# A change to a kernel

A Trainium2 kernel in raw Bass. Each change is traced through the code before it is run; then its result is given, and at the end why.

## The inputs

From the reference program:

~~~python
kernel_name = 'mk_decoder_preln_d2_seqx_r4_7cd703'
~~~

The reference program's inputs, by name, type and shape:

~~~text
x: float32 [16, 100, 256]
ctx_1024: float32 [16, 361, 256]
mask_BxSxS2_bk1: bool [16, 100, 361]
L0_attn_w_in: float32 [128, 256]
L0_attn_w_out: float32 [256, 128]
L0_attn_w_gate: float32 [256, 256]
L0_attn_b_gate: float32 [256]
L0_attn_log_decay: float32 [64]
L0_attn_frequency: float32 [64]
L0_attn_coupling: float32 [4, 16, 16]
L0_attn_w_mlp1: float32 [1024, 256]
L0_attn_b_mlp1: float32 [1024]
L0_attn_w_mlp2: float32 [256, 1024]
L0_attn_b_mlp2: float32 [256]
L0_attn_ln1_g: float32 [256]
L0_attn_ln1_b: float32 [256]
L0_attn_ln2_g: float32 [256]
L0_attn_ln2_b: float32 [256]
L0_xattn_Wq: float32 [256, 256]
L0_xattn_bq: float32 [256]
L0_xattn_Wk: float32 [256, 256]
L0_xattn_bk: float32 [256]
L0_xattn_Wv: float32 [256, 256]
L0_xattn_bv: float32 [256]
L0_xattn_Wo: float32 [256, 256]
L0_xattn_bo: float32 [256]
L0_ffn_group_centroids: float32 [8, 256]
L0_ffn_expert_centroids: float32 [32, 256]
L0_ffn_bias: float32 [32]
L0_ffn_wg: float32 [32, 256, 512]
L0_ffn_wu: float32 [32, 256, 512]
L0_ffn_wd: float32 [32, 512, 256]
L0_ffn_sg: float32 [256, 512]
L0_ffn_su: float32 [256, 512]
L0_ffn_sd: float32 [512, 256]
L1_attn_Wq: float32 [256, 256]
L1_attn_bq: float32 [256]
L1_attn_Wk: float32 [256, 256]
L1_attn_bk: float32 [256]
L1_attn_Wv: float32 [256, 256]
L1_attn_bv: float32 [256]
L1_attn_Wo: float32 [256, 256]
L1_attn_bo: float32 [256]
L1_xattn_Wq: float32 [256, 256]
L1_xattn_bq: float32 [256]
L1_xattn_Wk: float32 [256, 256]
L1_xattn_bk: float32 [256]
L1_xattn_Wv: float32 [256, 256]
L1_xattn_bv: float32 [256]
L1_xattn_Wo: float32 [256, 256]
L1_xattn_bo: float32 [256]
L1_ffn_gate_w: float32 [8, 256]
L1_ffn_gate_b: float32 [8]
L1_ffn_expert_bias: float32 [8]
L1_ffn_w1: float32 [8, 256, 1024]
L1_ffn_b1: float32 [8, 1024]
L1_ffn_w2: float32 [8, 1024, 256]
L1_ffn_b2: float32 [8, 256]
~~~

## The kernel

This version passes the check below. Parts that the changes do not touch are left out, as marked.

~~~python
from contextlib import contextmanager
import numpy as np
import concourse.bass as bass
from concourse import mybir
from concourse.alu_op_type import AluOpType as ALU
F32 = mybir.dt.float32
BF16 = mybir.dt.bfloat16
I32 = mybir.dt.int32
U32 = mybir.dt.uint32
U8 = mybir.dt.uint8
ACT = mybir.ActivationFunctionType
AX = mybir.AxisListType
P = 128
B, T, D = 16, 100, 256
G = 4
# ... lines 16 to 18 left out
H, DH = 16, 16
# ... lines 20 to 66 left out
BWIDTHS = [("ident_b", P), ("tile_diag", G * T), ("head_sel", H), ("before", T), ("ones_b", T)]
# ... lines 68 to 76 left out
SHIFT_ROW = 6 * DH
# ... lines 78 to 177 left out
    before = np.zeros((P, T), np.float32)
    before[:T] = (t[:, None] < t[None, :])
    c = {"ident_b": np.eye(P), "tile_diag": big.reshape(P, -1), "head_sel": head_sel,
         "before": before, "ones_b": np.ones((P, T))}
# ... lines 182 to 200 left out
        self.ins = ins
# ... lines 202 to 246 left out
    def sem(name):
        made.append(nc.alloc_semaphore(f"{label}_{name}"))
        return made[-1]
    def sbuf(name, shape, dt=F32):
        cm = nc.sbuf_tensor(f"{label}_{name}", shape, dt)
        cms.append(cm)
        return cm.__enter__()
# ... lines 254 to 277 left out
        NC_ = E0 + NGRP
# ... lines 279 to 369 left out
        v_norm = [sem(f"v_norm{k}") for k in range(3)]
        pe_xt = sem("pe_xt")
# ... lines 372 to 381 left out
        v_out = sem("v_out")
# ... lines 383 to 409 left out
        bank = [psum(f"bank{k}", [P, 512]) for k in range(8)]
# ... lines 411 to 413 left out
        def earlier(engine, semaphore, n, per=1):
            if not (isinstance(n, int) and n == 1):
                engine.wait_ge(semaphore, n * per - per)
        def wait_unit(engine, semaphore, n, u, back=0):
# ... lines 418 to 717 left out
def stage_queries(prog, layer):
# ... lines 719 to 723 left out
    NK = len(KINDS)
    STORED = (KD * len(Q_PARTS) * 16, KD * 16)
    with stage(nc, f"queries{layer}") as (sem, sbuf, psum):
        x_in, v_stat, g_rstd, v_norm = sem("x_in"), sem("v_stat"), sem("g_rstd"), sem("v_norm")
        v_link, v_apart = [sem(f"v_link{k}") for k in range(2)], sem("v_apart")
        pe_xt, a_xt, v_xt = sem("pe_xt"), sem("a_xt"), sem("v_xt")
# ... lines 730 to 749 left out
        bank = [psum(f"bank{k}", [P, 512]) for k in range(8)]
        def banks_of(kind, rot, m):
            return bank[(2 + 4 * kind + 2 * rot + m) % 8][:, 0:GT]
        def earlier(engine, semaphore, n, per=1):
# ... lines 754 to 924 left out
def stage_attention(prog, layer):
# ... lines 926 to 928 left out
    NK = (S2, T, S2)[layer]
    x_dram, out_dram = prog.x[(1, 3, 4)[layer]], prog.x[(2, 4, 5)[layer]]
    v_src = prog.xn_t if layer == 1 else prog.ins["ctx_t"]
    NKT = -(-NK // P)
    KEYS = [(k * P, min(P, NK - k * P)) for k in range(NKT)]
# ... lines 934 to 937 left out
    HB = min(512 // NK, 4)
    NU = H // (2 * HB)
    NQ = H // G
    NPU = NQ * NKT
    HH = H // 2
    at_unit = {-(-(u + 1) * (NPU - (NKT > 1)) // NU) - 1: u for u in range(NU)}
    if NKT > 1:
        LAST_AV, SHIFT_B, ROWS, TURN, OUT, SHIFT_A = 1, 2, 3, 5, 7, 9
        av_at = {3 * g + 4: g for g in range(NQ - 1)}
    else:
        LAST_AV, SHIFT_B, ROWS, TURN, OUT, SHIFT_A = 0, 0, 1, 2, 3, 3
        av_at = {g + 1: g for g in range(NQ - 1)}
    with stage(nc, f"attn{layer}") as (sem, sbuf, psum):
        def pair(label):
            return [sem(f"{label}{s}") for s in range(2)]
# ... lines 953 to 955 left out
        pe_score, v_max = pair("pe_score"), pair("v_max")
        v_split = [pair(f"v_split{h}_") for h in range(2)]
        pe_shift = [pair(f"pe_shift{h}_") for h in range(2)]
        a_shift = [pair(f"a_shift{h}_") for h in range(2)]
        pe_val, v_val = pair("pe_val"), pair("v_val")
# ... lines 961 to 963 left out
        pe_rows, v_rows, pe_turn, v_turn, pe_out, v_out = (
            pair(n) for n in ("pe_rows", "v_rows", "pe_turn", "v_turn", "pe_out", "v_out"))
# ... lines 966 to 977 left out
        val = [sbuf(f"val{s}", [P, NKT, H, 2 * DH]) for s in range(2)]
        prob = sbuf("prob", [P, 2, NKT, GT])
        nmax = [sbuf(f"nmax{s}", [T, H]) for s in range(2)]
        split = [[sbuf(f"split{h}_{s}", [T, 2, H], BF16) for s in range(2)] for h in range(2)]
# ... lines 982 to 989 left out
        ps_score = psum("ps_score", [P, 4, 512])
        ps_prob = [psum(f"ps_prob{k}", [P, 512]) for k in range(2)]
        ps_acc = psum("ps_acc", [P, 512])
        ps_misc = psum("ps_misc", [P, 512])
        ident, ident_b = prog.w("ident"), prog.c("ident_b")
# ... lines 995 to 1073 left out
                def score_unit(s, n, u, n_cur):
                    if u == 0 or u == NU // 2:
                        pe.wait_ge(half_in[2 * u // NU][s], n * (16 + 16 * len(K_PARTS)))
                    if u >= 2:
                        pe.wait_ge(v_max[s], n * NU - NU + u - 1)
                    elif n_cur is not None:
                        pe.wait_ge(v_val[1 - s], n_cur)
                    for j in range(2):
                        for hh in range(HB):
                            h = (u * 2 + j) * HB + hh
                            out = ps_score[0:WIDE_Q, (u % 2) * 2 + j, hh * NK:(hh + 1) * NK]
                            at_q, at_k = h % HH * T, h % HH * NK
                            ins = nc.tensor.matmul(out, q_sb[s][0:SHIFT_ROW, h // HH, at_q:at_q + WIDE_Q],
                                                   k_sb[s][0:SHIFT_ROW, h // HH, at_k:at_k + NK],
                                                   start=True, stop=True)
                    ins.then_inc(pe_score[s], 1)
                def values(s, n):
                    pe.wait_ge(src_in[s], n * 16)
                    for t, (at, rows_) in enumerate(KEYS):
                        if t % 2 == 0:
                            pe.wait_ge(v_max[s], n * NU - (1 if len(KEYS) > 2 and t < 2 else 0))
                        for k in range(KD):
                            ins = nc.tensor.matmul(ps_score[0:rows_, t, 0:D], src[s][:, k, at:at + rows_],
                                                   prog.w(f"{name}_wv", KD)[:, k, :], start=(k == 0), stop=(k == KD - 1))
                        ins.then_inc(pe_val[s], 1)
                def shift_rows(s, n, h):
                    pe.wait_ge(v_split[h][s], n)
                    nc.tensor.transpose(ps_misc[:].bitcast(BF16)[SHIFT_ROW:P, 0:T],
                                        split[h][s][:].rearrange("t a h -> t (a h)"), ident_b[0:T, 0:T]
                                        ).then_inc(pe_shift[h][s], 1)
# ... lines 1104 to 1203 left out
                def shift_rows(s, n, h):
                    act.wait_ge(pe_shift[h][s], n)
                    nc.scalar.copy(by_head(q_sb[s], h, T)[SHIFT_ROW:P],
                                   ps_misc[:].bitcast(BF16)[SHIFT_ROW:P, 0:T].unsqueeze(1).broadcast_to([32, HH, T])
                                   ).then_inc(a_shift[h][s], 1)
# ... lines 1209 to 1259 left out
                def split_shift(s, n, h):
                    here = nmax[s][:, h * HH:(h + 1) * HH]
                    ve.wait_ge(v_max[s], n * NU - NU + (h + 1) * NU // 2)
                    nc.vector.tensor_copy(split[h][s][:, 0, h * HH:(h + 1) * HH], here).then_inc(v_link[2 + h][s], 1)
                    ve.wait_ge(v_link[2 + h][s], n)
                    nc.vector.tensor_tensor(split[h][s][:, 1, h * HH:(h + 1) * HH], here,
                                            split[h][s][:, 0, h * HH:(h + 1) * HH], ALU.subtract
                                            ).then_inc(v_split[h][s], 1)
                def values(s, n):
                    for t, (_, rows_) in enumerate(KEYS):
                        ve.wait_ge(pe_val[s], n * NKT - (NKT - 1 - t))
                        ins = nc.vector.tensor_tensor(
                            val[s][0:rows_, t, :, 0:DH], ps_score[0:rows_, t, 0:D].rearrange("p (h d) -> p h d", h=H),
                            prog.w(f"{name}_bv_row")[0:rows_].rearrange("p (h d) -> p h d", h=H), ALU.add)
                    ins.then_inc(v_val[s], 1)
# ... lines 1275 to 1353 left out
def stage_self(prog):
    nc = prog.nc
    NQ = H // G
    HH = H // 2
    NU = NQ
# ... lines 1359 to 1370 left out
    SCORE_AT = {0: (0,), 1: (1, 2), 2: (3,)}
    AV_AT = {1: 0, 2: 1, 3: 2}
    LAST_AV, ROWS, TURN, OUT, SHIFT, VALUES = 0, 1, 2, 3, 3, 3
# ... lines 1374 to 1389 left out
    with stage(nc, "self") as (sem, sbuf, psum):
        def pair(label):
            return [sem(f"{label}{s}") for s in range(2)]
# ... lines 1393 to 1396 left out
        v_stats, v_mean, v_var, g_rstd, v_norm = (sem(n) for n in ("v_stats", "v_mean", "v_var", "g_rstd", "v_norm"))
# ... lines 1398 to 1404 left out
        g_base, pe_score, v_max, v_coarse, v_split, pe_shift, a_shift = (
            sem(n) for n in ("g_base", "pe_score", "v_max", "v_coarse", "v_split", "pe_shift", "a_shift"))
        pe_val, a_val, pe_prob, a_prob, pe_av, a_acc = (
            sem(n) for n in ("pe_val", "a_val", "pe_prob", "a_prob", "pe_av", "a_acc"))
        pe_rows, v_den, v_rows, pe_turn, a_turn, pe_out, v_out = (
# ... lines 1410 to 1434 left out
        val = [sbuf(f"val{s}", [P, H, 2 * DH]) for s in range(2)]
        prob = sbuf("prob", [P, 2, GT])
        nmax = [sbuf(f"nmax{s}", [T, H]) for s in range(2)]
        split = [sbuf(f"split{s}", [T, 2, H], BF16) for s in range(2)]
# ... lines 1439 to 1444 left out
        ps_score = [psum(f"ps_score{k}", [P, 512]) for k in range(2)]
        ps_prob = [psum(f"ps_prob{k}", [P, 512]) for k in range(2)]
        ps_acc = psum("ps_acc", [P, 512])
        ps_misc = psum("ps_misc", [P, 512])
        ring = [psum(f"ring{k}", [P, 512]) for k in range(2)]
        ident, ident_b = prog.w("ident"), prog.c("ident_b")
# ... lines 1451 to 1458 left out
        def here(b):
# ... lines 1460 to 1462 left out
        with nc.Block() as block:
# ... lines 1464 to 1511 left out
            def _(pe):
# ... lines 1513 to 1545 left out
                def score_unit(b, u):
# ... lines 1547 to 1561 left out
                def shift_rows(b):
                    pe.wait_ge(v_split, b + 1)
                    nc.tensor.transpose(ps_score[1][:].bitcast(BF16)[SHIFT_ROW:P, 0:T],
                                        split[b % 2][:].rearrange("t a h -> t (a h)"), ident_b[0:T, 0:T]
                                        ).then_inc(pe_shift, 1)
                def values(b):
                    pe.wait_ge(v_max, b * NU + NU - 1)
                    for k in range(KD):
                        ins = nc.tensor.matmul(ps_score[0][0:T, 0:D], xt[b // G % 2][:, k, b % G * T:(b % G + 1) * T],
                                               prog.w("s_wv", KD)[:, k, :], start=(k == 0), stop=(k == KD - 1))
                    ins.then_inc(pe_val, 1)
# ... lines 1573 to 1659 left out
            def _(act):
# ... lines 1661 to 1670 left out
                def shift_rows(b):
                    s, cols = here(b)
                    act.wait_ge(pe_shift, b + 1)
                    for h in range(2):
                        nc.scalar.copy(q_sb[s][SHIFT_ROW:P, h, :, cols],
                                       ps_score[1][:].bitcast(BF16)[SHIFT_ROW:P, 0:T].unsqueeze(1).broadcast_to([32, HH, T])
                                       ).then_inc(a_shift, 1)
                def values(b):
                    act.wait_ge(pe_val, b + 1)
                    nc.scalar.copy(val[b % 2][0:T, :, 0:DH], ps_score[0][0:T, 0:D].rearrange("p (h d) -> p h d", h=H)
                                   ).then_inc(a_val, 1)
# ... lines 1682 to 1744 left out
            def _(ve):
# ... lines 1746 to 1783 left out
                def score_unit(b, u):
                    ve.wait_ge(pe_score, b * NU + u + 1)
                    nc.vector.tensor_reduce(nmax[b % 2][:, u * G:(u + 1) * G],
                                            ps_score[u % 2][0:T, 0:GT].rearrange("p (h n) -> p h n", h=G), AX.X, ALU.max,
                                            negate=True).then_inc(v_max, 1)
                def split_shift(b):
                    ve.wait_ge(v_max, (b + 1) * NU)
                    nc.vector.tensor_copy(split[b % 2][:, 0, :], nmax[b % 2][:]).then_inc(v_coarse, 1)
                    ve.wait_ge(v_coarse, b + 1)
                    nc.vector.tensor_tensor(split[b % 2][:, 1, :], nmax[b % 2][:], split[b % 2][:, 0, :], ALU.subtract
                                            ).then_inc(v_split, 1)
                def to_rows(b):
                    ve.wait_ge(pe_rows, b + 1)
                    heads = ps_misc[0:T, :].rearrange("p (h d) -> p h d", h=H)
                    nc.vector.reciprocal(rden[:], heads[:, :, DH]).then_inc(v_den, 1)
# ... lines 1799 to 1801 left out
                def project(b):
                    ve.wait_ge(g_base, b + 1)
                    ve.wait_ge(pe_out, b + 1)
                    nc.vector.tensor_tensor(prog.x2[:, b, :], ps_misc[0:T, 0:D], base[b % 2][:], ALU.add
                                            ).then_inc(v_out, 1)
                    ve.wait_ge(v_out, b + 1)
# ... lines 1808 to 1814 left out
                def normalise4(b):
# ... lines 1816 to 1818 left out
                    nc.vector.tensor_scalar(xh4[:, b % G, :], prog.x2[:, b, :], mv4[:, b % 2, 0:1], rstd4[:, b % 2:b % 2 + 1],
                                            ALU.subtract, ALU.mult).then_inc(v_norm4, 1)
# ... lines 1821 to 1866 left out
            def _(g):
                def root(m):
                    g.wait_ge(v_var, m + 1)
                    if m > 0:
                        g.wait_ge(v_norm, G * m)
# ... lines 1872 to 1880 left out
                def set_base(b):
                    if b >= 2:
                        g.wait_ge(v_out, b - 1)
# ... lines 1884 to 1896 left out
def stage_cross_experts(prog):
    nc = prog.nc
    KEYS = [(at, min(P, S2 - at)) for at in range(0, S2, P)]
    NKT = len(KEYS)
    HH = H // 2
    NU = HH
    NQ = H // G
    NPU = NQ * NKT
# ... lines 1905 to 1914 stand in the diff
        for m in range(NG - 1):
            at = (b - (G * m + G + 1)) * NPU + k - LOGITS - 1
            if at in ROUTE_AT and ROUTE_AT.index(at) != POS_PART:
                return m, ROUTE_AT.index(at)
        return None
    def counted_group(b):
        return (b - (G + 3)) // G if b >= G + 3 and (b - (G + 3)) % G == 0 else None
    with stage(nc, "cross0") as (sem, sbuf, psum):
        def pair(label):
            return [sem(f"{label}{s}") for s in range(2)]
# ... lines 1925 to 1931 stand in the diff
            sem(n) for n in ("pe_rows", "v_den", "v_rows", "pe_turn", "a_turn", "pe_out", "v_out"))
        consts_set, heads_set = sem("consts_set"), sem("heads_set")
# ... lines 1934 to 1941 stand in the diff
        zero_set, zeroed, scattered = sem("zero_set"), sem("zeroed"), sem("scattered")
        pe_up, a_up, v_up, pe_down, v_shared, shared_stored = (
# ... lines 1944 to 1946 left out
        w_in = [pair(f"w_in{k}_") for k in range(3)]
        rows_in, pe_turned, v_turned = pair("rows_in"), pair("pe_turned"), pair("v_turned")
# ... lines 1949 to 1951 left out
        pe_sum, a_out, added = pair("pe_sum"), pair("a_out"), sem("added")
# ... lines 1953 to 1955 left out
        xin = [sbuf(f"xin{s}", [T, D]) for s in range(2)]
        base = [sbuf(f"base{s}", [T, D]) for s in range(2)]
# ... lines 1958 to 1964 stand in the diff
        turned = sbuf("turned", [P, KD, T])
        bias_wide = sbuf("bias_wide", [P, KD, T])
# ... lines 1967 to 1971 left out
        xf = sbuf("xf", [T, 2, D])
        sq = sbuf("sq", [T, D])
        length = sbuf("length", [T, 3, 2])
        sc = sbuf("sc", [T, G, NC_])
# ... lines 1976 to 2019 left out
        up = [home(prob_flat, s * NUP * CAP, [NUP, CAP]) for s in range(2)]
        ps_score = psum("ps_score", [P, 4, 512])
# ... lines 2022 to 2028 stand in the diff
        LOGIT_COLS, POS_COLS = 256, 384
        def by_head(tile, h, n):
            return tile[:, h, 0:HH * n].rearrange("p (h n) -> p h n", h=HH)
        def earlier(engine, semaphore, n, per=1):
# ... lines 2033 to 2036 left out
        with nc.Block() as block:
            @block.sync
            def _(sp):
# ... lines 2040 to 2052 left out
                def store_rows(c):
                    sp.wait_ge(v_norm, c + 1)
                    sp.dma_start(prog.ln_rows[c * T:(c + 1) * T], xf[:, c % 2, :]).then_inc(rows_stored[c % 2], 16)
# ... lines 2056 to 2069 left out
                for b in range(B):
                    if b + 2 < B:
                        sp.wait_ge(pe_val, NKT * (b + 1))
# ... lines 2073 to 2075 left out
                        sp.wait_ge(pe_prob, NPU * b + NPU // 2)
# ... lines 2077 to 2079 left out
                    if b + 2 < B:
                        sp.wait_ge(pe_prob, NPU * (b + 1))
# ... lines 2082 to 2087 left out
                sp.wait_ge(pe_prob, NPU * (B - 1))
# ... lines 2089 to 2110 left out
            def _(pe):
                def score_unit(b, u):
                    s, h2 = b % 2, u * 2 // NU
                    if u % (NU // 2) == 0:
# ... lines 2115 to 2122 stand in the diff
                        ins = nc.tensor.matmul(ps_score[:, (u % 2) * 2 + j, 0:S2],
                                               q_sb[s][0:SHIFT_ROW, h2, at_q:at_q + P],
                                               k_sb[s][0:SHIFT_ROW, h2, at_k:at_k + S2], start=True, stop=True)
                    ins.then_inc(pe_score, 1)
                def values(b):
                    s = b % 2
                    pe.wait_ge(src_in[s], 16 * (b // 2 + 1))
                    for t, (at, rows_) in enumerate(KEYS):
                        if t == 0:
                            pe.wait_ge(v_max, NU * b + NU - 1)
                        if t == 2:
                            pe.wait_ge(v_max, NU * b + NU)
                        for k in range(KD):
# ... lines 2136 to 2151 stand in the diff
                        h = q4 * G + j
                        at_q, at_k = h % HH * T, h % HH * S2 + at
                        ins = nc.tensor.matmul(ps_prob[k % 2][:, j * T:(j + 1) * T],
# ... lines 2155 to 2157 left out
                def weigh_values(b, q4):
                    if q4 == 0:
                        pe.wait_ge(a_val, NKT * (b + 1))
                        if b > 0:
                            pe.wait_ge(a_acc, b)
                    for t, (_, rows_) in enumerate(KEYS):
                        pe.wait_ge(a_prob, b * NPU + q4 * NKT + t + 1)
                        for j in range(G):
                            ins = nc.tensor.matmul(ps_acc[32 * j:32 * j + 32, q4 * T:(q4 + 1) * T],
                                                   val[b % 2][0:rows_, t, q4 * G + j, :],
                                                   prob[0:rows_, q4 % 2, t, j * T:(j + 1) * T],
                                                   start=(t == 0), stop=(t == NKT - 1))
# ... lines 2170 to 2175 stand in the diff
                def turn(b):
                    pe.wait_ge(v_rows, b + 1)
                    for k in range(KD):
                        ins = nc.tensor.transpose(ps_misc[:, k * T:(k + 1) * T],
# ... lines 2180 to 2188 left out
                def turn_normal(c, bank):
                    pe.wait_ge(v_norm, c + 1)
                    for k in range(KD):
                        ins = nc.tensor.transpose(bank[:, k * T:(k + 1) * T], xf[:, c % 2, k * P:(k + 1) * P],
                                                  ident[0:T, 0:T])
                    ins.then_inc(pe_xt, 1)
                def logits(c, bank):
                    pe.wait_ge(a_xt, c + 1)
                    for k in range(KD):
                        ins = nc.tensor.matmul(bank[0:T, LOGIT_COLS:LOGIT_COLS + NC_],
                                               prog.xt2[:, k, c * T:(c + 1) * T], prog.cent_t[:, k, :],
                                               start=(k == 0), stop=(k == KD - 1))
                    ins.then_inc(pe_logits, 1)
                def positions(m, bank):
                    pe.wait_ge(v_hot, m + 1)
                    for j in range(G):
                        out = bank[0:T, POS_COLS + j * E0:POS_COLS + (j + 1) * E0]
                        nc.tensor.matmul(out, prog.c("before")[0:T, :], any_hot[:, j, :], start=True, stop=False)
                        for before in range(j):
                            nc.tensor.matmul(out, prog.c("ones_b")[0:T, :], any_hot[:, before, :],
                                             start=False, stop=False)
                        ins = nc.tensor.matmul(out, prog.c("ones_b")[0:T, :], prior[:], start=False, stop=True)
                    ins.then_inc(pe_pos, 1)
# ... lines 2212 to 2235 left out
                for k in range(KD):
                    ins = nc.tensor.matmul(ps_misc[0:T, 0:D], bias_wide[:, k, :], prog.w("x0_wo", KD)[:, k, :],
                                           start=(k == 0), stop=(k == KD - 1))
                ins.then_inc(pe_bias, 1)
# ... lines 2240 to 2265 stand in the diff
                        if k == OUT and b > 0:
# ... lines 2267 to 2295 stand in the diff
                shared_up(0, 3)
                turn_normal(last, ps_acc)
                shared_down(0, 0)
                logits(last, ps_acc)
# ... lines 2300 to 2306 stand in the diff
                for u in range(NUP):
                    shared_up(2, u)
# ... lines 2309 to 2360 left out
            def _(act):
                def exp(b, k):
                    q4, t = k // NKT, k % NKT
                    rows_ = KEYS[t][1]
                    act.wait_ge(pe_prob, b * NPU + k + 1)
                    if t == 0 and b * NQ + q4 >= 2:
                        act.wait_ge(pe_av, b * NQ + q4 - 1)
                    nc.scalar.activation(prob[0:rows_, q4 % 2, t, :], ps_prob[k % 2][0:rows_, 0:GT], ACT.Exp,
                                         scale=DH ** -0.5).then_inc(a_prob, 1)
# ... lines 2370 to 2380 stand in the diff
                def turn_normal(c, bank):
                    act.wait_ge(pe_xt, c + 1)
# ... lines 2383 to 2392 stand in the diff
                        act.wait_ge(v_rows_put, m)
                    nc.scalar.activation(gates[:], gap[:], ACT.Exp).then_inc(a_exp, 1)
                def shared_up(m, u):
# ... lines 2396 to 2398 left out
                    nc.scalar.activation(prog.act2[:, u, :], ps_score[:, (u % 2) * 2, 0:GT], ACT.Silu).then_inc(a_up, 1)
                for s in range(2):
                    for h in range(2):
                        nc.scalar.copy(by_head(k_sb[s], h, S2)[SHIFT_ROW:P],
                                       prog.c("head_sel")[SHIFT_ROW:P, h * HH:(h + 1) * HH].unsqueeze(2)
# ... lines 2404 to 2434 stand in the diff
                shared_up(1, 2)
                soften(NG - 1)
                shared_up(1, 3)
# ... lines 2438 to 2440 left out
                def expert(e):
# ... lines 2442 to 2453 left out
                    for t in range(2):
                        nc.scalar.activation(ye[s][:, t, :], ps_sum[s][0:HALF, t, :], ACT.Identity,
                                             scale=weight[:, 2 * e + t:2 * e + t + 1]).then_inc(a_out[s], 1)
# ... lines 2457 to 2459 left out
            def _(ve):
# ... lines 2461 to 2466 left out
                def score_unit(b, u):
                    ve.wait_ge(pe_score, b * NU + u + 1)
# ... lines 2469 to 2483 stand in the diff
                    nc.vector.reciprocal(rden[:], heads[:, :, DH]).then_inc(v_den, 1)
                    ve.wait_ge(v_den, b + 1)
                    nc.vector.tensor_tensor(rows[:], heads[:, :, 0:DH], rden[:].unsqueeze(2).broadcast_to([T, H, DH]),
                                            ALU.mult).then_inc(v_rows, 1)
                def project(b):
                    ve.wait_ge(g_base, b + 1)
                    ve.wait_ge(pe_out, b + 1)
                    nc.vector.tensor_tensor(prog.x2[:, b, :], ps_misc[0:T, 0:D], base[b % 2][:], ALU.add
                                            ).then_inc(v_out, 1)
                    ve.wait_ge(v_out, b + 1)
# ... lines 2494 to 2499 left out
                                            ).then_inc(v_var, 1)
                def normalise(c):
# ... lines 2502 to 2523 stand in the diff
                    elif part == 1:
                        chained()
                        for j in range(G):
                            ins = nc.vector.max_index(gidx[:, j, :], gtop[:, j, :], sc[:, j, E0:NC_])
                        link(nc.vector.tensor_tensor(
                            es[:], sc[:, :, 0:E0], prog.w("f0_bias_row")[0:T].unsqueeze(1).broadcast_to([T, G, E0]),
# ... lines 2530 to 2558 left out
                    elif part == 6:
# ... lines 2560 to 2565 left out
                        nc.vector.tensor_tensor(gap[:], etop[:, :, 0:TOPK],
                                                etop[:, :, 0:1].broadcast_to([T, G, TOPK]), ALU.subtract).then_inc(v_gap, 1)
# ... lines 2568 to 2584 left out
                    elif part == POS_PART:
                        ve.wait_ge(pe_pos, m + 1)
                        nc.vector.tensor_tensor(
                            prod[:], hot[:],
                            bank[0:T, POS_COLS:POS_COLS + G * E0].rearrange("p (g e) -> p g e", g=G).unsqueeze(2)
                            .broadcast_to([T, G, TOPK, E0]), ALU.mult).then_inc(v_pos, 1)
# ... lines 2591 to 2593 left out
                    elif part == 11:
                        ve.wait_ge(v_hot, m + 1)
                        link(nc.vector.tensor_reduce(prior_add[:], any_hot[:].rearrange("p g e -> p e g"), AX.X, ALU.add))
                        ve.wait_ge(v_pos, m + 1)
# ... lines 2598 to 2630 left out
                def shared_out(m):
                    ve.wait_ge(pe_down, m + 1)
                    for h in range(2):
                        here = prog.x2[:, m * G + 2 * h:m * G + 2 * h + 2, :]
# ... lines 2635 to 2643 left out
                for s in range(2):
                    nc.vector.memset(q_sb[s][0:SHIFT_ROW, :, HH * T:], 0.0)
# ... lines 2646 to 2653 stand in the diff
                ins.then_inc(consts_set, 1)
                ve.wait_ge(pe_bias, 1)
                nc.vector.tensor_tensor(bias_sum[:], ps_misc[0:T, 0:D], prog.w("x0_bo_row")[0:T], ALU.add
                                        ).then_inc(v_bias, 1)
                ve.wait_ge(consts_set, 1)
                for u in range(NU):
# ... lines 2660 to 2697 stand in the diff
                gated(1, 0)
                for part in range(6, 8):
                    route(NG - 1, part, None)
                gated(1, 1)
                route(NG - 1, HOT_PART, None)
# ... lines 2703 to 2718 left out
                nc.vector.tensor_copy(weight[:], ps_misc[0:HALF, 2 * E0:4 * E0]).then_inc(v_tokens, 1)
# ... lines 2720 to 2739 left out
            def _(g):
                def set_base(b):
                    if b >= 2:
                        g.wait_ge(v_out, b - 1)
# ... lines 2744 to 2746 left out
                def root(c):
                    g.wait_ge(v_var, c + 1)
                    if c >= 2:
                        g.wait_ge(v_norm, c - 1)
                    nc.gpsimd.tensor_tensor(rstd[:, c % 2:c % 2 + 1], var[:, c % 2:c % 2 + 1], prog.half_neg[0:T, 0:1],
# ... lines 2752 to 2760 stand in the diff
                    nc.gpsimd.tensor_scalar(length[:, 2, c % 2:c % 2 + 1], length[:, 1, c % 2:c % 2 + 1], 1e12, None,
                                            ALU.min).then_inc(g_inverse, 1)
                    g.wait_ge(g_inverse, c + 1)
# ... lines 2764 to 2816 left out
def stage_route1(prog):
    nc = prog.nc
    x_dram = prog.x[5]
    with stage(nc, "route1") as (sem, sbuf, psum):
        x_in, v_stat, g_rstd, v_norm = sem("x_in"), sem("v_stat"), sem("g_rstd"), sem("v_norm")
        v_link = [sem(f"v_link{k}") for k in range(7)]
        v_apart, v_count, v_front = sem("v_apart"), sem("v_count"), [sem(f"v_front{k}") for k in range(2)]
        pe_xt, a_xt, v_xt, pe_logits = sem("pe_xt"), sem("a_xt"), sem("v_xt"), sem("pe_logits")
# ... lines 2825 to 2832 left out
        xf = sbuf("xf", [T, G, D])
        kept = sbuf("kept", [T, B, D])
        xt = sbuf("xt", [P, KD, GT])
        logits = sbuf("logits", [T, G, E1])
# ... lines 2837 to 2853 left out
        bank = [psum(f"bank{k}", [P, 512]) for k in range(4)]
        def earlier(engine, semaphore, n, per=1):
# ... lines 2856 to 3021 left out
def stage_experts1(prog):
# ... lines 3023 to 3026 left out
    with stage(nc, "experts1") as (sem, sbuf, psum):
        def pair(label):
            return [sem(f"{label}{s}") for s in range(2)]
        w1_in, b1_in, w2_in, b2_in = pair("w1_in"), pair("b1_in"), pair("w2_in"), pair("b2_in")
        rows_in, pe_xt, v_xt = pair("rows_in"), pair("pe_xt"), pair("v_xt")
        pe_h = [pair(f"pe_h{q}_") for q in range(2)]
        a_h = [pair(f"a_h{q}_") for q in range(2)]
        pe_down, v_out, stored = pair("pe_down"), pair("v_out"), pair("stored")
# ... lines 3035 to 3045 left out
        def earlier(engine, semaphore, n, per=1):
# ... lines 3047 to 3158 left out
def stage_combine1(prog):
    nc = prog.nc
    with stage(nc, "combine1") as (sem, sbuf, psum):
        x_in, got_in = ([sem(f"{n}{k}") for k in range(NG)] for n in ("x_in", "got_in"))
        v_out, stored = sem("v_out"), sem("stored")
        got = sbuf("got", [T, B, D])
        acc = sbuf("acc", [T, B, D])
        with nc.Block() as block:
            @block.sync
            def _(sp):
                for k in range(NG):
                    here = slice(k * G, (k + 1) * G)
                    sp.dma_start(acc[:, here], prog.x[5][here].rearrange("g t d -> t g d")).then_inc(x_in[k], 16)
                for k in range(NG):
                    here = slice(k * G, (k + 1) * G)
# ... lines 3174 to 3182 left out
            def _(ve):
                for k in range(NG):
                    here = slice(k * G, (k + 1) * G)
# ... lines 3186 to 3205 left out
    ins = {name[3:]: nc.dram_tensor(name, a.shape, mybir.dt.from_np(a.dtype), kind="ExternalInput").ap()
           for name, a in arrays.items()}
# ... lines 3208 to 3211 left out
~~~

## The check

Each version is built for the chip and then run in the instruction-level simulator with its race detector on. The run must end, and the outputs must be finite and agree with the reference within bounds. A version can fail by a data race, a semaphore race, a deadlock, NaN or inf, wrong values, a read of memory that it has not written, or a refusal by the build. The simulator fills memory that was never written with NaN and refuses most reads of bytes that still belong to an earlier tile.

## Change 1, to the kernel above

~~~diff
--- before.py
+++ after.py
@@ -1905,10 +1905,10 @@
     NC_ = E0 + NGRP
     Q_WIDE = -(-((HH - 1) * T + P) // 32) * 32
     K_WIDE = -(-((HH - 1) * S2 + NKT * P) // 32) * 32
-    SCORE_AT = {1: 0, 2: 1, 4: 2, 5: 3, 6: 4, 8: 5, 9: 6, 10: 7}
+    SCORE_AT = {0: 0, 1: 1, 2: 2, 4: 3, 5: 4, 6: 5, 7: 6, 8: 7}
     AV_AT = {4: 0, 7: 1, 10: 2}
-    LAST_AV, SHIFT_B, ROWS, TURN, OUT, SHIFT_A = 1, 2, 3, 5, 7, 9
-    STATS, NORMAL, LOGITS, SOFTEN = 8, 11, 1, 8
+    LAST_AV, SHIFT_B, SCALED, ROWS, TURN, OUT, SHIFT, VALUES = 1, 0, 2, 3, 5, 7, 10, 11
+    STATS, NORMAL, TURN_NORMAL, LOGITS, SOFTEN = 8, 10, 11, 1, 8
     ROUTE_AT = (0, 2, 4, 6, 8, 10, 12, 14, 16, 20, 23, 25, 27, 29, 31, 33)
     HOT_PART, POS_PART = 8, 10
     def route_part(b, k):
@@ -1925,7 +1925,7 @@
         half_in = [pair(f"half_in{h}_") for h in range(2)]
         src_in, x_in = pair("src_in"), pair("x_in")
         g_base, pe_score, v_max = sem("g_base"), sem("pe_score"), sem("v_max")
-        v_coarse, v_split, pe_shift, a_shift = (pair(n) for n in ("v_coarse", "v_split", "pe_shift", "a_shift"))
+        v_coarse, v_split, pe_shift, a_shift = (sem(n) for n in ("v_coarse", "v_split", "pe_shift", "a_shift"))
         pe_val, a_val, pe_prob, a_prob, pe_av, a_acc = (
             sem(n) for n in ("pe_val", "a_val", "pe_prob", "a_prob", "pe_av", "a_acc"))
         pe_rows, v_den, v_rows, pe_turn, a_turn, pe_out, v_out = (
@@ -1934,8 +1934,8 @@
         v_bias_wide, pe_bias, v_bias = sem("v_bias_wide"), sem("pe_bias"), sem("v_bias")
         v_stats, v_mean, v_var, g_rstd, v_norm = (
             sem(n) for n in ("v_stats", "v_mean", "v_var", "g_rstd", "v_norm"))
-        v_square, g_length, g_inverse = sem("v_square"), sem("g_length"), sem("g_inverse")
-        pe_xt, a_xt, pe_logits, v_scaled = sem("pe_xt"), sem("a_xt"), sem("pe_logits"), sem("v_scaled")
+        a_square, g_length, g_inverse = sem("a_square"), sem("g_length"), sem("g_inverse")
+        pe_xt, a_xt, pe_logits, a_scaled = sem("pe_xt"), sem("a_xt"), sem("pe_logits"), sem("a_scaled")
         rows_stored = pair("rows_stored")
         v_chain, v_gap, a_exp, v_hot, pe_pos, v_pos, v_rows_put = (
             sem(n) for n in ("v_chain", "v_gap", "a_exp", "v_hot", "pe_pos", "v_pos", "v_rows_put"))
@@ -1958,7 +1958,7 @@
         val = [sbuf(f"val{s}", [P, NKT, H, 2 * DH]) for s in range(2)]
         prob = sbuf("prob", [P, 2, NKT, GT])
         nmax = [sbuf(f"nmax{s}", [T, H]) for s in range(2)]
-        split = [[sbuf(f"split{h}_{s}", [T, 2, H], BF16) for s in range(2)] for h in range(2)]
+        split = [sbuf(f"split{s}", [T, 2, H], BF16) for s in range(2)]
         acc = sbuf("acc", [P, GT])
         rden = sbuf("rden", [T, H])
         rows = sbuf("rows", [T, H, DH])
@@ -2022,7 +2022,6 @@
         ps_prob = [psum(f"ps_prob{k}", [P, 512]) for k in range(2)]
         ps_acc = psum("ps_acc", [P, 512])
         ps_misc = psum("ps_misc", [P, 512])
-        spare_bank = ps_score[:, 3, :]
         ps_pre = [ps_score[:, m, :].rearrange("p (a n) -> p a n", a=2) for m in range(NUP)]
         ps_sum = [ps_prob[s][:].rearrange("p (t d) -> p t d", t=2) for s in range(2)]
         ident, ident_b = prog.w("ident"), prog.c("ident_b")
@@ -2115,8 +2114,11 @@
                         pe.wait_ge(half_in[h2][s], (16 + 16 * len(K_PARTS)) * (b // 2 + 1))
                     if u >= 2:
                         pe.wait_ge(v_max, b * NU + u - 1)
+                    elif b > 0 and u == 0:
+                        pe.wait_ge(a_val, NKT * b - 1)
                     elif b > 0:
                         pe.wait_ge(a_val, NKT * b)
+                        pe.wait_ge(a_shift, 2 * b)
                     for j in range(2):
                         h = 2 * u + j
                         at_q, at_k = h % HH * T, h % HH * S2
@@ -2136,16 +2138,16 @@
                             ins = nc.tensor.matmul(ps_score[0:rows_, t, 0:D], src[s][:, k, at:at + rows_],
                                                    prog.w("x0_wv", KD)[:, k, :], start=(k == 0), stop=(k == KD - 1))
                         ins.then_inc(pe_val, 1)
-                def shift_rows(b, h):
-                    pe.wait_ge(v_split[h], b + 1)
-                    nc.tensor.transpose(ps_misc[:].bitcast(BF16)[SHIFT_ROW:P, 0:T],
-                                        split[h][b % 2][:].rearrange("t a h -> t (a h)"), ident_b[0:T, 0:T]
-                                        ).then_inc(pe_shift[h], 1)
+                def shift_rows(b):
+                    pe.wait_ge(v_split, b + 1)
+                    nc.tensor.transpose(ps_score[:, 3, :].bitcast(BF16)[SHIFT_ROW:P, 0:T],
+                                        split[b % 2][:].rearrange("t a h -> t (a h)"), ident_b[0:T, 0:T]
+                                        ).then_inc(pe_shift, 1)
                 def prob_unit(b, k):
                     s, q4, t = b % 2, k // NKT, k % NKT
                     at, done = KEYS[t][0], b * NPU + k
                     if k % (NPU // 2) == 0:
-                        pe.wait_ge(a_shift[2 * k // NPU], b + 1)
+                        pe.wait_ge(a_shift, 2 * b + 2 * k // NPU + 1)
                     if done >= 2:
                         pe.wait_ge(a_prob, done - 1)
                     for j in range(G):
@@ -2170,6 +2172,10 @@
                     ins.then_inc(pe_av, 1)
                 def to_rows(b):
                     pe.wait_ge(a_acc, b + 1)
+                    if b > 0:
+                        pe.wait_ge(a_scaled, b)
+                    if counted_group(b + 1) is not None:
+                        pe.wait_ge(v_pos, counted_group(b + 1) + 1)
                     for q4 in range(NQ):
                         ins = nc.tensor.transpose(ps_misc[0:T, q4 * P:(q4 + 1) * P], acc[:, q4 * T:(q4 + 1) * T], ident)
                     ins.then_inc(pe_rows, 1)
@@ -2240,26 +2246,22 @@
                 pe.wait_ge(consts_set, 1)
                 for u in range(NU):
                     score_unit(0, u)
+                shift_rows(0)
+                values(0)
                 pe.wait_ge(v_bias, 1)
-                shift_rows(0, 0)
-                values(0)
                 pe.wait_ge(heads_set, 4)
                 for b in range(B):
                     for k in range(NPU):
                         prob_unit(b, k)
-                        if k == LOGITS and b >= 2:
-                            logits(b - 2, spare_bank)
-                            if counted_group(b) is not None:
-                                positions(counted_group(b), spare_bank)
                         if k == LAST_AV and b > 0:
                             weigh_values(b - 1, NQ - 1)
+                        if k == LOGITS and b >= 2:
+                            logits(b - 2, ps_misc)
+                            if counted_group(b) is not None:
+                                positions(counted_group(b), ps_misc)
                         if k in AV_AT:
                             weigh_values(b, AV_AT[k])
-                        if k == SHIFT_B:
-                            pe.wait_ge(a_shift[0], b + 1)
-                            shift_rows(b, 1)
                         if k == ROWS and b > 0:
-                            pe.wait_ge(a_shift[1], b + 1)
                             to_rows(b - 1)
                         if k == TURN and b > 0:
                             turn(b - 1)
@@ -2267,29 +2269,19 @@
                             project(b - 1)
                         if b + 1 < B:
                             if k in SCORE_AT:
-                                if SCORE_AT[k] == 1 and b >= 2:
-                                    pe.wait_ge(v_scaled, b - 1)
-                                    if counted_group(b) is not None:
-                                        pe.wait_ge(v_pos, counted_group(b) + 1)
                                 score_unit(b + 1, SCORE_AT[k])
-                            if k == SHIFT_A:
-                                if b > 0:
-                                    pe.wait_ge(v_out, b)
-                                else:
-                                    pe.wait_ge(a_shift[1], 1)
-                                shift_rows(b + 1, 0)
-                    if b + 1 < B:
-                        values(b + 1)
-                    if b > 0:
-                        turn_normal(b - 1, spare_bank)
+                            if k == SHIFT:
+                                shift_rows(b + 1)
+                            if k == VALUES:
+                                values(b + 1)
+                        if k == TURN_NORMAL and b > 0:
+                            turn_normal(b - 1, ps_misc)
                 last = B - 1
                 weigh_values(last, NQ - 1)
+                logits(last - 1, ps_misc)
                 shared_up(0, 0)
-                pe.wait_ge(v_out, last)
                 to_rows(last)
-                logits(last - 1, spare_bank)
                 turn(last)
-                pe.wait_ge(v_scaled, last)
                 shared_up(0, 1)
                 project(last)
                 shared_up(0, 2)
@@ -2300,7 +2292,7 @@
                 shared_down(0, 1)
                 for u in range(NUP):
                     shared_up(1, u)
-                pe.wait_ge(v_scaled, last + 1)
+                pe.wait_ge(a_scaled, last + 1)
                 positions(NG - 1, ps_acc)
                 for h in range(2):
                     shared_down(1, h)
@@ -2370,11 +2362,11 @@
                 def keep_acc(b):
                     act.wait_ge(pe_av, NQ * (b + 1))
                     nc.scalar.copy(acc[:], ps_acc[:, 0:GT]).then_inc(a_acc, 1)
-                def values(b):
-                    for t, (_, rows_) in enumerate(KEYS):
-                        act.wait_ge(pe_val, NKT * b + t + 1)
-                        nc.scalar.copy(val[b % 2][0:rows_, t, :, 0:DH],
-                                       ps_score[0:rows_, t, 0:D].rearrange("p (h d) -> p h d", h=H)).then_inc(a_val, 1)
+                def values(b, t):
+                    rows_ = KEYS[t][1]
+                    act.wait_ge(pe_val, NKT * b + t + 1)
+                    nc.scalar.copy(val[b % 2][0:rows_, t, :, 0:DH],
+                                   ps_score[0:rows_, t, 0:D].rearrange("p (h d) -> p h d", h=H)).then_inc(a_val, 1)
                 def turn(b):
                     act.wait_ge(pe_turn, b + 1)
                     nc.scalar.copy(turned[:].rearrange("p k t -> p (k t)"), ps_misc[:, 0:KD * T]).then_inc(a_turn, 1)
@@ -2383,10 +2375,21 @@
                     nc.scalar.copy(prog.xt2[:, :, c * T:(c + 1) * T],
                                    bank[:, 0:KD * T].rearrange("p (k t) -> p k t", k=KD)).then_inc(a_xt, 1)
                 def shift_rows(b, h):
-                    act.wait_ge(pe_shift[h], b + 1)
+                    act.wait_ge(pe_shift, b + 1)
                     nc.scalar.copy(by_head(q_sb[b % 2], h, T)[SHIFT_ROW:P],
-                                   ps_misc[:].bitcast(BF16)[SHIFT_ROW:P, 0:T].unsqueeze(1).broadcast_to([32, HH, T])
-                                   ).then_inc(a_shift[h], 1)
+                                   ps_score[:, 3, :].bitcast(BF16)[SHIFT_ROW:P, 0:T].unsqueeze(1).broadcast_to([32, HH, T])
+                                   ).then_inc(a_shift, 1)
+                def squares(c):
+                    act.wait_ge(v_norm, c + 1)
+                    if c > 0:
+                        act.wait_ge(a_square, c)
+                    nc.scalar.activation(sq[:], xf[:, c % 2, :], ACT.Square, accum_out=length[:, 0, c % 2:c % 2 + 1]
+                                         ).then_inc(a_square, 1)
+                def scaled(c, bank):
+                    act.wait_ge(g_inverse, c + 1)
+                    act.wait_ge(pe_logits, c + 1)
+                    nc.scalar.activation(sc[:, c % G, :], bank[0:T, LOGIT_COLS:LOGIT_COLS + NC_], ACT.Copy,
+                                         scale=length[:, 2, c % 2:c % 2 + 1]).then_inc(a_scaled, 1)
                 def soften(m):
                     act.wait_ge(v_gap, m + 1)
                     if m > 0:
@@ -2404,31 +2407,42 @@
                                        .broadcast_to([32, HH, S2])).then_inc(heads_set, 1)
                 act.wait_ge(consts_set, 1)
                 shift_rows(0, 0)
-                values(0)
+                for t in range(NKT - 1):
+                    values(0, t)
                 for b in range(B):
                     for k in range(NPU):
                         exp(b, k)
                         if k == SHIFT_B:
                             shift_rows(b, 1)
-                        if k == SHIFT_A and b + 1 < B:
-                            shift_rows(b + 1, 0)
+                            values(b, NKT - 1)
+                            if b >= 2:
+                                turn_normal(b - 2, ps_misc)
                         if k == LAST_AV and b > 0:
                             keep_acc(b - 1)
+                        if k == SCALED and b >= 2:
+                            scaled(b - 2, ps_misc)
                         if k == TURN and b > 0:
                             turn(b - 1)
                         if k == SOFTEN and b + 1 < B and counted_group(b + 1) is not None:
                             soften(counted_group(b + 1))
-                    if b + 1 < B:
-                        values(b + 1)
-                    if b > 0:
-                        turn_normal(b - 1, spare_bank)
+                        if k == SHIFT and b + 1 < B:
+                            shift_rows(b + 1, 0)
+                        if k == VALUES and b + 1 < B:
+                            for t in range(NKT - 1):
+                                values(b + 1, t)
+                        if k == VALUES and b > 0:
+                            squares(b - 1)
                 last = B - 1
+                turn_normal(last - 1, ps_misc)
                 keep_acc(last)
+                scaled(last - 1, ps_misc)
                 shared_up(0, 0)
                 turn(last)
                 shared_up(0, 1)
                 shared_up(0, 2)
+                squares(last)
                 turn_normal(last, ps_acc)
+                scaled(last, ps_acc)
                 shared_up(0, 3)
                 shared_up(1, 0)
                 shared_up(1, 1)
@@ -2469,15 +2483,14 @@
                     nc.vector.tensor_reduce(nmax[b % 2][:, 2 * u:2 * u + 2],
                                             ps_score[0:T, (u % 2) * 2:(u % 2) * 2 + 2, 0:S2], AX.X, ALU.max, negate=True
                                             ).then_inc(v_max, 1)
-                    if (u + 1) % (NU // 2) == 0:
-                        split_shift(b, (u + 1) * 2 // NU - 1)
-                def split_shift(b, h):
-                    here, into = nmax[b % 2][:, h * HH:(h + 1) * HH], split[h][b % 2]
-                    ve.wait_ge(v_max, b * NU + (h + 1) * NU // 2)
-                    nc.vector.tensor_copy(into[:, 0, h * HH:(h + 1) * HH], here).then_inc(v_coarse[h], 1)
-                    ve.wait_ge(v_coarse[h], b + 1)
-                    nc.vector.tensor_tensor(into[:, 1, h * HH:(h + 1) * HH], here, into[:, 0, h * HH:(h + 1) * HH],
-                                            ALU.subtract).then_inc(v_split[h], 1)
+                    if u + 1 == NU:
+                        split_shift(b)
+                def split_shift(b):
+                    ve.wait_ge(v_max, (b + 1) * NU)
+                    nc.vector.tensor_copy(split[b % 2][:, 0, :], nmax[b % 2][:]).then_inc(v_coarse, 1)
+                    ve.wait_ge(v_coarse, b + 1)
+                    nc.vector.tensor_tensor(split[b % 2][:, 1, :], nmax[b % 2][:], split[b % 2][:, 0, :], ALU.subtract
+                                            ).then_inc(v_split, 1)
                 def to_rows(b):
                     ve.wait_ge(pe_rows, b + 1)
                     heads = ps_misc[0:T, :].rearrange("p (h d) -> p h d", h=H)
@@ -2502,22 +2515,14 @@
                     ve.wait_ge(g_rstd, c + 1)
                     if c >= 2:
                         ve.wait_ge(pe_xt, c - 1)
+                        ve.wait_ge(a_square, c - 1)
                         ve.wait_ge(rows_stored[c % 2], c // 2 * 16)
                     nc.vector.tensor_scalar(xf[:, c % 2, :], prog.x2[:, c, :], mv[:, c % 2, 0:1], rstd[:, c % 2:c % 2 + 1],
                                             ALU.subtract, ALU.mult).then_inc(v_norm, 1)
-                def squares(c):
-                    ve.wait_ge(v_norm, c + 1)
-                    nc.vector.tensor_tensor_reduce(sq[:], xf[:, c % 2, :], xf[:, c % 2, :], 1.0, 0.0, ALU.mult,
-                                                   ALU.add, length[:, 0, c % 2:c % 2 + 1]).then_inc(v_square, 1)
-                def scaled(c, bank):
-                    ve.wait_ge(g_inverse, c + 1)
-                    ve.wait_ge(pe_logits, c + 1)
-                    nc.vector.tensor_scalar(sc[:, c % G, :], bank[0:T, LOGIT_COLS:LOGIT_COLS + NC_],
-                                            length[:, 2, c % 2:c % 2 + 1], None, ALU.mult).then_inc(v_scaled, 1)
                 def route(m, part, bank):
                     per_group = "p g (n e) -> p (g n) e"
                     if part == 0:
-                        ve.wait_ge(v_scaled, G * (m + 1))
+                        ve.wait_ge(a_scaled, G * (m + 1))
                         for j in range(G):
                             ins = nc.vector.max(gtop[:, j, :], sc[:, j, E0:NC_])
                         link(ins)
@@ -2646,8 +2651,6 @@
                     nc.vector.memset(k_sb[s][:, :, HH * S2:], 0.0)
                     nc.vector.memset(val[s][:, :, :, DH:DH + 1], 1.0)
                     nc.vector.memset(val[s][:, :, :, DH + 1:], 0.0)
-                    for h in range(2):
-                        ins = nc.vector.memset(split[h][s][:], 0.0)
                 link(nc.vector.tensor_copy(choice[:, :, 0].rearrange("p (b k) -> p b k", b=B),
                                            prog.w("tok_id")[0:T].unsqueeze(2).broadcast_to([T, B, TOPK])))
                 ins = nc.vector.memset(length[:], 0.0)
@@ -2660,38 +2663,29 @@
                     score_unit(0, u)
                 for b in range(B):
                     for k in range(NPU):
+                        if k == SCALED and b >= 2 and counted_group(b) is not None:
+                            route(counted_group(b), POS_PART, ps_misc)
                         if k == ROWS and b > 0:
                             to_rows(b - 1)
-                        if k == LOGITS and b >= 2:
-                            if counted_group(b) is not None:
-                                ve.wait_ge(pe_pos, counted_group(b) + 1)
-                            scaled(b - 2, spare_bank)
-                            if counted_group(b) is not None:
-                                route(counted_group(b), POS_PART, spare_bank)
                         if k == OUT and b > 0:
                             project(b - 1)
+                        if b + 1 < B and k in SCORE_AT:
+                            score_unit(b + 1, SCORE_AT[k])
                         if k == STATS and b > 0:
                             moments(b - 1)
-                        if b + 1 < B:
-                            if k in SCORE_AT:
-                                score_unit(b + 1, SCORE_AT[k])
                         if k == NORMAL and b > 0:
                             normalise(b - 1)
-                            squares(b - 1)
                         if route_part(b, k) is not None:
                             route(*route_part(b, k), None)
                 last = B - 1
                 to_rows(last)
                 gated(0, 0)
-                scaled(last - 1, spare_bank)
                 project(last)
                 moments(last)
                 gated(0, 1)
                 normalise(last)
-                squares(last)
                 gated(0, 2)
                 gated(0, 3)
-                scaled(last, ps_acc)
                 for part in range(6):
                     route(NG - 1, part, None)
                 shared_out(0)
@@ -2752,9 +2746,9 @@
                                             ALU.pow).then_inc(g_rstd, 1)
                     g.wait_ge(g_rstd, c + 1)
                 def inverse_length(c):
-                    g.wait_ge(v_square, c + 1)
+                    g.wait_ge(a_square, c + 1)
                     if c >= 2:
-                        g.wait_ge(v_scaled, c - 1)
+                        g.wait_ge(a_scaled, c - 1)
                     nc.gpsimd.tensor_tensor(length[:, 1, c % 2:c % 2 + 1], length[:, 0, c % 2:c % 2 + 1],
                                             prog.half_neg[0:T, 0:1], ALU.pow).then_inc(g_length, 1)
                     g.wait_ge(g_length, c + 1)
~~~

### Trace

1. The diff, in order.
   - Schedule constants change: `SCORE_AT` becomes slots 0 to 2 and 4 to 8, `SHIFT_B` 0, `SCALED` 2, `SHIFT` 10, `VALUES` 11, `NORMAL` 10 and `TURN_NORMAL` 11.
   - `v_coarse`, `v_split`, `pe_shift` and `a_shift` become single semaphores. `v_square` and `v_scaled` become `a_square` and `a_scaled`.
   - `split` becomes one tile per parity, and its memset goes.
   - `spare_bank` goes. The shift transpose moves to `ps_score` bank 3; logits, positions and `turn_normal` move to `ps_misc`.
   - `score_unit` gets a looser wait on `a_val` for unit 0 and a wait on `a_shift` for unit 1, and `to_rows` gets waits on `a_scaled` and `v_pos`.
   - The PE loop and tail are reordered.
   - ACT splits `values` by t, gains `squares` and `scaled`, and its loop and tail change.
   - VE loses those two and `normalise` gains a wait. GpSimd waits on the new names.

2. Sizes. `values` waits specially at t == 2 and uses banks 0..2, so NKT = 3, NPU = 12 and NU = 8. HH = 8.

3. Do the new slots of `ps_score` collide? Unit 0 of batch b writes banks 0 and 1 after `a_val >= 3b - 1`, which covers copies t = 0 and 1 of batch b-1. Unit 1 writes banks 2 and 3 after `a_val >= 3b` and `a_shift >= 2b`, covering the t = 2 copy and both shift copies. For b = 1 these are 2, 3 and 2. The transpose into bank 3 follows `v_split`, itself after `v_max` (b+1)*8. Values into banks 0 and 1 follow unit 6 by `v_max` 8b+7, and bank 2 follows 8b+8. The bank use is ordered.

4. Is `split` fully written? `split[b % 2][:, 0, :]` and `[:, 1, :]` are both written over all H columns, so the dropped memset is not needed. Its reuse at b+2 follows `pe_score` of later units, which PE issues after the earlier transpose, and the Trainium skill's TensorE page says matmuls complete in program order. Closed.

5. Do the shift waits advance? At b, PE k = 0 waits `a_shift >= 2b+1`, which ACT gave at k = 10 of the previous trip (before the loop for b = 0). Unit 1 at k = 1 needs 2b+2; ACT gives it at k = 0, after `exp(b,0)`. The next thing there, `turn_normal(b-2)`, waits on a transpose issued at k = 11 of trip b-1. No cycle in the loop.

6. Who holds `ps_misc`? PE `turn_normal(b-1)` at k = 11 waits `v_norm >= b`, which comes after VE's `project(b-1)` and its `v_out` wait. Logits at k = 1 wait `a_xt`, so the ACT copy has ended. `to_rows(b-1)` waits `a_scaled >= b-1` and, in counted trips, `v_pos`. For trip 7 these are 6 and 1. At the last row, `to_rows(15)` waits `a_scaled` 15, given by the tail's `scaled(14)`. The writes are ordered.

7. Does ACT's `scaled` read that bank while PE writes positions? The old VE wait on `pe_pos` before `scaled` is gone. At trip 7, ACT has already passed `exp(7,2)`, which waits for a probability matmul issued after the positions at k = 1. In-order PE completion covers the gap.

8. Does VE's POS read meet ACT's `scaled` read? `route(m, POS_PART, ps_misc)` waits only `pe_pos`; `scaled` waits `g_inverse` and `pe_logits`. Nothing printed orders these two reads of one bank at trips 7, 11 and 15. The Trainium skill's PSUM page counts read against read on one bank and quadrant as a collision. This is a possible fault, and whether the detector flags two reads is not shown.

9. The moved statistics. `squares(c)` writes `length[:, 0, c%2]` after `v_norm`; GpSimd reads after `a_square`; `scaled` reads `length[:, 2, ...]` after `g_inverse`. `normalise(c)` waits `a_square >= c-1` before refilling `xf`. GpSimd's rewrite of `length[:, 2, ...]` waits `a_scaled >= c-1`. `ACT.Copy` with a per-partition scale and PSUM input is in the engine's form. `sc` slot reuse at `scaled(4m+4)` follows `v_norm`, after route parts 0 to 3; whether later parts read `sc` is left out.

10. The tail, ACT side. The new order is `squares(last)`, `turn_normal(last, ps_acc)`, `scaled(last, ps_acc)`, `shared_up(0, 3)`. `scaled(15)` waits `pe_logits >= 16`. ACT runs in queue order, so `shared_up(0, 3)`, which writes `prog.act2[:, 3, :]` and increments `a_up`, cannot start before the sixteenth logits finish.

11. The tail, PE side, unchanged: `shared_up(0, 3)`, `turn_normal(last, ps_acc)`, `shared_down(0, 0)`, `logits(last, ps_acc)`. So `pe_logits` reaches 16 only after `shared_down(0, 0)`. What does that need? It is the down projection of group 0, and the hidden width is spread over `act2[:, u, :]`, u = 0..3. `shared_out` treats h as a pair of batches, `m * G + 2 * h`, so the printed use suggests that h = 0 contracts over all four u. It then needs VE's `gated(0, 3)`, which needs ACT's `shared_up(0, 3)`. The body and waits of `shared_down` are left out; if h halved the hidden width instead, chunk 3 would not be needed. That reading would keep two batches' sums open in one bank between calls, and fits `shared_out` less well.

12. Does that close a ring? ACT `scaled(15)` waits for PE's logits; PE's `shared_down(0, 0)` waits for `gated(0, 3)`; VE's `gated(0, 3)` waits for ACT's unit 3, queued behind `scaled(15)`. In the old order `scaled(last)` stood on VE behind `gated(0, 3)` and ACT went straight on to unit 3, so no ring existed.

13. Weighing. The main loop's reuse of banks is guarded. The unordered bank reads of step 8 are possible, dependent on the detector. The ring of steps 10 to 12 holds on every schedule if `shared_down(0, 0)` needs all four hidden chunks, as the printed use indicates. The forecast is a hang in the tail, with the hidden body of `shared_down` as the main doubt.

Verdict before the run: it deadlocks (chance of passing: 32 in 100).

### Result

The version failed with a data race.

~~~text
PsumBankConflict: PSUM bank conflict (core 0): Activation READ(cross0_ps_misc) and the earlier DVE READ(cross0_ps_misc) both use PSUM bank 7, partitions 0-31, and nothing orders them: the earlier instruction is DVE instruction #553 and engine Activation is only synchronized with DVE instructions through #548.
Prior Instruction I-8592 : DVE TensorTensor wait:S[cross0_pe_pos]>=1 out=[dt.float32@cross0_prod_set:[[512, 100], [1, 512]]] in=[dt.float32@cross0_hot_set:[[512, 100], [1, 512]], dt.float32@cross0_ps_misc_set+384:[[512, 100], [32, 4], [0, 4], [1, 32]]] op=AluOpType.mult  update:S[cross0_v_pos]++1
Current Instruction I-7256 : ACT Activation wait:S[cross0_pe_logits]>=6 out=[dt.float32@cross0_sc_set+40:[[160, 100], [1, 40]]] in=[dt.float32@cross0_ps_misc_set+256:[[512, 100], [1, 40]], 0, dt.float32@cross0_length_set+5:[[6, 100], [1, 1]], 0] func=ActivationFunctionType.Copy  update:S[cross0_a_scaled]++1
~~~

## Trying a fix

Step 8 found it: at trip 7 Activation's `scaled(5)` (`cross0_pe_logits` >= 6) and the DVE's POS part (`cross0_pe_pos` >= 1) read bank 7 unordered. The DVE needs a wait on `a_scaled`. Steps 10 to 12 name a likely second fault, mended by moving `scaled(last, ps_acc)`.

~~~diff
--- before.py
+++ after.py
@@ -2443,6 +2443,6 @@
                 squares(last)
                 turn_normal(last, ps_acc)
+                shared_up(0, 3)
                 scaled(last, ps_acc)
-                shared_up(0, 3)
                 shared_up(1, 0)
                 shared_up(1, 1)
@@ -2665,4 +2665,5 @@
                     for k in range(NPU):
                         if k == SCALED and b >= 2 and counted_group(b) is not None:
+                            ve.wait_ge(a_scaled, b - 1)
                             route(counted_group(b), POS_PART, ps_misc)
                         if k == ROWS and b > 0:
~~~

`scaled(b-2)` gives increment b-1, so the DVE's read follows Activation's at trips 7, 11 and 15. The new wait closes no ring: neither Activation's `scaled(b-2)` nor what stands before it on that queue waits for anything that the DVE issues behind the new wait. In the tail, `shared_up(0, 3)` no longer stands behind the last logits, while `positions` still waits for `a_scaled` 16. The left-out GpSimd order and later accesses to `sc` remain the main risk. Chance of passing: 80 in 100.

The patched version passed the check.

The run confirms that the patched version passes, with no further fault that the check finds; it was not run on a chip. The wait cures the conflict, giving up the overlap of the two reads at trips 7, 11 and 15, and the rest of the change stands. Moving `scaled(last, ps_acc)` guards against a ring that rests on the left-out body of `shared_down`: a guess, which no run tested alone.

## Why change 1 failed

The deciding rule, from the Trainium skill's PSUM page: two engines may not access one bank and quadrant at once, even to read disjoint columns. The page measured ScalarE reads against VectorE reads raising `PSUM_COLLISION`, with colliding readers mostly getting wrong data, so results on a chip would suffer when the reads overlap.

Before the change both reads were VE instructions on one queue, `scaled` first, so one engine could not meet itself. Moving `scaled` to ACT removed that.

The trace in hindsight. Step 8 found the exact pair and trips, then discounted it: "whether the detector flags two reads is not shown". The check runs with a race detector, and the PSUM page that step 8 cites counts read against read as a collision, so the pair deserved more weight. Step 13 also ranked the two faults wrongly. It put a tail ring resting on the omitted body of `shared_down` above a fault in printed lines that the loop meets at trip 7, before any tail instruction of ACT.

Step 6 rightly ordered PE's writes by `a_scaled` and `v_pos`, but those waits sit on PE and order neither reader against the other. Step 7's closing holds. Step 5 passed over `values(b, NKT - 1)`, which ACT issues between the second shift copy and `turn_normal(b-2)`; PE issues its matmuls no later than k = 11 of trip b-1, so the step's conclusion stands.

The ring of steps 10 to 12 was neither shown nor refuted: the first run failed earlier, and the patched version lacks the order that the ring needs, since ACT issues `shared_up(0, 3)` before `scaled(last, ps_acc)`.

To carry over. When two accesses to one PSUM bank and quadrant come to stand on different engines, reads included and even at disjoint columns, look for waits that order one after the other, directly or through another engine. It is not enough that each reader waits for its own matmul, or that a later TensorE write waits for both.
